# A change to a kernel

A Trainium2 kernel in Tile for eight cores. Each change is traced through the code before it is run; then its result is given, and at the end why.

## The inputs

From the reference program:

~~~python
kernel_name = 'mk_adaln_d1_jaxref_r8_c24b73'
~~~

The reference program's inputs, by name, type and shape, before any split over the cores:

~~~text
L0_attn_x: bfloat16 [4, 512, 256]
L0_attn_wq: bfloat16 [256, 256]
L0_attn_wk: bfloat16 [256, 256]
L0_attn_wv: bfloat16 [256, 256]
L0_attn_wo: bfloat16 [256, 256]
L0_ffn_gate_w: bfloat16 [32, 256]
L0_ffn_gate_up_proj: bfloat16 [32, 192, 256]
L0_ffn_down_proj: bfloat16 [32, 256, 96]
L0_ffn_shared_gate_w: bfloat16 [512, 256]
L0_ffn_shared_up_w: bfloat16 [512, 256]
L0_ffn_shared_down_w: bfloat16 [256, 512]
L0_ffn_shared_expert_gate_w: bfloat16 [1, 256]
L0_c: bfloat16 [4, 256]
L0_wmod: bfloat16 [256, 1536]
~~~

## The kernel

This version passes the check below.

~~~python
import concourse.bass as bass
import concourse.tile as tile
from concourse import mybir
from concourse.masks import make_identity
AF = mybir.ActivationFunctionType
ALU = mybir.AluOpType
AX = mybir.AxisListType
ET = mybir.EngineType
BF = mybir.dt.bfloat16
F32 = mybir.dt.float32
I32 = mybir.dt.int32
HEADROOM = 80.0
MAX_SPREAD = 148.0
FLAG_BITS = 0x3F7D70A4
EARLY = 3
GROUPS = [list(range(8))]
SIDES = ("left", "right")
def input_shard_spec():
    allc = ("core_a", "core_b", "hbm")
    return {
        "L0_attn_x": (("core_a", "core_b"), None, None),
        "L0_c": (("core_a", "core_b"), None),
        "L0_ffn_gate_up_proj": (allc, None, None),
        "L0_ffn_down_proj": (allc, None, None),
        "L0_ffn_shared_gate_w": (allc, None),
        "L0_ffn_shared_up_w": (allc, None),
        "L0_ffn_shared_down_w": (None, allc),
    }
def kernel(tc, ins, outs):
    nc = tc.nc
    x = ins["L0_attn_x"]
    wq, wk, wv, wo = (ins["L0_attn_w" + s] for s in "qkvo")
    gw = ins["L0_ffn_gate_w"]
    gu = ins["L0_ffn_gate_up_proj"]
    dn = ins["L0_ffn_down_proj"]
    sgw, suw, sdw = ins["L0_ffn_shared_gate_w"], ins["L0_ffn_shared_up_w"], ins["L0_ffn_shared_down_w"]
    segw = ins["L0_ffn_shared_expert_gate_w"]
    cin, wmod = ins["L0_c"], ins["L0_wmod"]
    out = outs[0]
    import contextlib
    with contextlib.ExitStack() as st:
        man = contextlib.ExitStack()
        man.enter_context(tc.manual_schedule(engines={ET.PE, ET.Activation, ET.DVE, ET.Pool}))
        cp = st.enter_context(tc.tile_pool(name="const", bufs=1))
        wp = st.enter_context(tc.tile_pool(name="work", bufs=2))
        pa = st.enter_context(tc.tile_pool(name="pacc", bufs=2, space=bass.MemoryType.PSUM))
        pt = st.enter_context(tc.tile_pool(name="ptp", bufs=2, space=bass.MemoryType.PSUM))
        pbx = [contextlib.ExitStack() for _ in range(2)]
        pbs = [pbx[i].enter_context(tc.tile_pool(name=f"pbig{i}", bufs=1, space=bass.MemoryType.PSUM, side=SIDES[i])) for i in range(2)]
        pms = [None, None]
        def to_moe(i):
            pbx[i].close()
            pms[i] = st.enter_context(tc.tile_pool(name=f"pmoe{i}", bufs=2, space=bass.MemoryType.PSUM, side=SIDES[i]))
        def big(i):
            return pbs[i % 2].tile([128, 1024], F32, name="big", tag="big")
        def acc():
            return pa.tile([128, 512], F32, name="acc", tag="acc")
        def tp(shape, dt):
            return pt.tile(shape, dt, name="tp", tag="tp")
        x_sb = cp.tile([128, 4, 256], BF, name="x_sb")
        xv = x[0].rearrange("(t p) d -> p t d", p=128)
        nc.sync.dma_start(out=x_sb[:, 0:2], in_=xv[:, 0:2])
        nc.scalar.dma_start(out=x_sb[:, 2:4], in_=xv[:, 2:4])
        w_sb = {nm: cp.tile([128, 2, 256], BF, name="w_sb_" + nm) for nm in "kqvo"}
        def wload(eng, nm, w):
            eng.dma_start(out=w_sb[nm][:], in_=w.rearrange("(b p) i -> p b i", p=128))
        cT = cp.tile([128, 2], BF, name="cT")
        nc.scalar.dma_start(out=cT[:], in_=cin[0].rearrange("(k p) -> p k", p=128))
        wload(nc.sync, "k", wk)
        wload(nc.scalar, "q", wq)
        wm = cp.tile([128, 2, 1536], BF, name="wm")
        wmv = wmod.rearrange("(k p) j -> p k j", p=128)
        gu_sb = cp.tile([128, 6, 256], BF, name="gu_sb")
        nc.sync.dma_start(out=wm[:, :, 0:512], in_=wmv[:, :, 0:512])
        nc.sync.dma_start(out=gu_sb[:], in_=gu.rearrange("e n d -> (e n) d").rearrange("(j p) d -> p j d", p=128))
        wload(nc.sync, "v", wv)
        dn_sb = cp.tile([128, 4, 2, 96], BF, name="dn_sb")
        nc.sync.dma_start(out=dn_sb[:].rearrange("p e b f -> p (e b) f"),
                          in_=dn.rearrange("e n d -> (e n) d").rearrange("(j p) d -> p j d", p=128))
        nc.sync.dma_start(out=wm[:, :, 512:1536], in_=wmv[:, :, 512:1536])
        sh_sb = cp.tile([128, 256], BF, name="sh_sb")
        nc.sync.dma_start(out=sh_sb[0:64], in_=sgw[:, :])
        nc.sync.dma_start(out=sh_sb[64:128], in_=suw[:, :])
        sd_sb = cp.tile([128, 2, 64], BF, name="sd_sb")
        nc.sync.dma_start(out=sd_sb[:], in_=sdw.rearrange("(b p) f -> p b f", p=128))
        gw_sb = cp.tile([33, 256], BF, name="gw_sb")
        nc.sync.dma_start(out=gw_sb[0:32], in_=gw[:, :])
        nc.sync.dma_start(out=gw_sb[32:33], in_=segw[:, :])
        wload(nc.sync, "o", wo)
        pid_sp = nc.sync.partition_id()
        own_sp = pid_sp % 2
        x_own = cp.tile([128, 2, 256], BF, name="x_own")
        nc.sync.dma_start(out=x_own[:], in_=x[0, bass.ds(own_sp * 256, 256), :].rearrange("(t p) d -> p t d", p=128))
        own_pe = nc.tensor.partition_id() % 2
        own_off = own_pe * 256
        wz = cp.tile([128, 512], BF, name="wz")
        ws = cp.tile([128, 1], F32, name="ws")
        wqT = cp.tile([128, 2, 16, 32], BF, name="wqT")
        wkT = cp.tile([128, 2, 16, 32], BF, name="wkT")
        identf = cp.tile([128, 128], F32, name="identf")
        ident = cp.tile([128, 128], BF, name="ident")
        mhalf = cp.tile([128, 4], F32, name="mhalf")
        ones16 = cp.tile([128, 1], F32, name="ones16")
        head = cp.tile([128, 1], F32, name="head")
        hmask = cp.tile([128, 4, 32], BF, name="hmask")
        bones = cp.tile([128, 80], F32, name="bones")
        bo4 = cp.tile([128, 4], F32, name="bo4")
        vaug = cp.tile([128, 4, 16, 17], BF, name="vaug")
        sel = cp.tile([128, 9, 128], BF, name="sel")
        modB = cp.tile([128, 6], F32, name="modB")
        gb = cp.tile([128, 256], F32, name="gb")
        gbr = cp.tile([128, 256], F32, name="gbr")
        gbm = cp.tile([128, 256], F32, name="gbm")
        gbn = cp.tile([128, 256], F32, name="gbn")
        screp = cp.tile([128, 2, 128], BF, name="screp")
        woT = cp.tile([128, 2, 256], BF, name="woT")
        gwf = cp.tile([128, 256], BF, name="gwf")
        cbs = [cp.tile([128, 128], BF, name=f"cb{t}") for t in range(2)]
        sdd = cp.tile([128, 2, 2, 64], BF, name="sdd")
        gwT = cp.tile([128, 2, 33], BF, name="gwT")
        gs_sb = cp.tile([128, 4, 4, 128], BF, name="gs_sb")
        ds_sb = cp.tile([128, 4, 256], BF, name="ds_sb")
        mv = cp.tile([128, 4, 2], F32, name="mv")
        h_tok = cp.tile([128, 4, 256], BF, name="h_tok")
        rstd = cp.tile([128, 4], F32, name="rstd")
        vcp, acp, gcp = nc.vector.tensor_copy, nc.scalar.copy, nc.gpsimd.tensor_copy
        def warm(n, cols=512):
            p = pt.tile([128, 512], F32, name="tp", tag="tp")
            for _ in range(n):
                nc.tensor.matmul(p[:, 0:cols], wz[:, 0:128], wz[:, 0:cols], start=True, stop=True)
        nc.vector.memset(wz[:], 0.0)
        nc.scalar.activation(ws[:], wz[:, 0:1], AF.Tanh)
        make_identity(nc, identf[:])
        nc.gpsimd.memset(mhalf[:], -0.5)
        nc.gpsimd.memset(bones[:], 0.0)
        nc.gpsimd.memset(hmask[:], 0.0)
        warm(6)
        nc.vector.memset(wkT[:], 0.0)
        nc.vector.memset(wqT[:], 0.0)
        qM = cp.tile([128, 2, 4, 4, 128], BF, name="qM")
        nc.gpsimd.memset(qM[:, 0, 2:4], 0.0)
        nc.gpsimd.memset(qM[:, 1], 0.0)
        bst = [cp.tile([128, 6], F32, name=f"bst{i}") for i in range(4)]
        def bn(i):
            nc.vector.bn_stats(bst[i][:], x_sb[:, i, :])
        def aggr(i):
            nc.vector.bn_aggr(mv[:, i, :], bst[i][:])
        def rs(i):
            nc.vector.tensor_scalar(rstd[:, i:i + 2], mv[:, i:i + 2, 1], 1e-5, None, op0=ALU.add)
            nc.gpsimd.tensor_tensor(rstd[:, i:i + 2], rstd[:, i:i + 2], mhalf[:, 0:2], op=ALU.pow)
        def norm(i):
            nc.vector.tensor_scalar(h_tok[:, i, :], x_sb[:, i, :], mv[:, i, 0:1], rstd[:, i:i + 1],
                                    op0=ALU.subtract, op1=ALU.mult)
        def wtr(nm, alloc=None):
            p = (alloc or tp)([128, 2, 256], BF)
            for k in range(2):
                for b in range(2):
                    nc.tensor.transpose(p[:, k, b * 128:(b + 1) * 128], w_sb[nm][:, b, k * 128:(k + 1) * 128], ident[:])
            return p
        def wev(p, dst, padded, engs):
            for k in range(2):
                if padded:
                    engs[k](dst[:, k, :, 0:16], p[:, k, :].rearrange("p (h d) -> p h d", d=16))
                else:
                    engs[k](dst[:, k, :], p[:, k, :])
        vcp(ident[:], identf[:])
        bn(0)
        bn(1)
        aggr(0)
        bn(2)
        aggr(1)
        rs(0)
        bn(3)
        aggr(2)
        aggr(3)
        rs(2)
        nc.vector.tensor_reduce(ones16[:], identf[:, 16:128:32], axis=AX.X, op=ALU.add)
        nc.vector.tensor_reduce(bo4[:], identf[:].rearrange("p (g r) -> p g r", g=4)[:, :, 0:16], axis=AX.X, op=ALU.add)
        nc.vector.tensor_scalar(head[:], ones16[:], HEADROOM, None, op0=ALU.mult)
        hc = cp.tile([128, 2], F32, name="hc")
        nc.vector.tensor_scalar(hc[:], cT[:], 0.5, None, op0=ALU.mult)
        thc = cp.tile([128, 2], F32, name="thc")
        nc.scalar.activation(thc[:], cT[:], AF.Tanh, scale=0.5)
        norm(0)
        norm(1)
        sc = cp.tile([128, 2], BF, name="sc")
        nc.vector.scalar_tensor_tensor(sc[:], thc[:], 1.0, hc[:], op0=ALU.add, op1=ALU.mult)
        wev(wtr("k"), wkT, True, (acp, acp))
        wev(wtr("q"), wqT, True, (acp, acp))
        norm(2)
        norm(3)
        modA = cp.tile([128, 4], F32, name="modA")
        pmA = tp([128, 4], F32)
        for q in range(2):
            for b in range(2):
                for k in range(2):
                    nc.tensor.matmul(pmA[:, 2 * q + b:2 * q + b + 1], wm[:, k, q * 256 + b * 128:q * 256 + b * 128 + 128],
                                     sc[:, k:k + 1], start=k == 0, stop=k == 1)
        vcp(modA[:, 0:2], pmA[:, 0:2])
        nc.vector.tensor_scalar(modA[:, 2:4], pmA[:, 2:4], 1.0, None, op0=ALU.add)
        vcp(hmask[:, :, 16], bo4[:])
        vcp(bones[:].rearrange("p (b r) -> p b r", r=20)[:, :, 0:4], bo4[:].unsqueeze(1).to_broadcast([128, 4, 4]))
        mine = [cp.tile([128, 3, 2, 128], BF, name=f"mine{k}") for k in range(2)]
        mine_d = cp.tile([128, 768], BF, name="mine_d")
        mine_s = cp.tile([128, 512], BF, name="mine_s")
        every = [cp.tile([128, 8, 768], BF, name=f"every{k}") for k in range(2)]
        every_d = cp.tile([128, 8, 768], BF, name="every_d")
        every_s = cp.tile([128, 8, 512], BF, name="every_s")
        def gutr(k):
            p = tp([128, 768], BF)[:] if k else pa.tile([128, 1024], BF, name="acc", tag="acc")[:, 0:768]
            for j in range(6):
                nc.tensor.transpose(p[:, j * 128:(j + 1) * 128], gu_sb[:, j, k * 128:(k + 1) * 128], ident[:])
            return p.rearrange("p (e g f c) -> p g f e c", e=4, g=2, f=3)
        def guev(p, k, g, cpy):
            cpy(mine[k][:, :, g, :].rearrange("p f (e c) -> p f e c", e=4), p[:, g])
        def spread(f, dst, src):
            with tc.collective(replica_groups=GROUPS, shared_outs=[dst[:]], sems=1, stream="w%d" % f) as cc:
                (recv,) = cc.sems
                inc = cc.remote_dma_broadcast_einops(dst[:], src, remote_sem=recv, repeat="R p f -> S p R f")
                cc.wait_inc(recv, inc, acquire=[dst[:]])
        hT = cp.tile([128, 2, 512], BF, name="hT")
        hb = [pbs[i].tile([128, 2048], BF, name="big", tag="big") for i in range(2)]
        hp = [hb[k][:, 0:512] for k in range(2)]
        def htr(i):
            for k in range(2):
                nc.tensor.transpose(hp[k][:, i * 128:(i + 1) * 128], h_tok[:, i, k * 128:(k + 1) * 128], ident[:])
        wvT = cp.tile([128, 2, 256], BF, name="wvT")
        dcp = cp.tile([128, 2, 3, 4, 32], BF, name="dcp")
        for i in range(4):
            htr(i)
        nc.vector.tensor_scalar(hT[:, 0, :], hp[0], modA[:, 2:3], modA[:, 0:1], op0=ALU.mult, op1=ALU.add)
        nc.scalar.activation(hT[:, 1, :], hp[1], AF.Identity, scale=modA[:, 3:4], bias=modA[:, 1:2])
        hold = {}
        pmS = cp.tile([128, 6], F32, name="pmS")
        def mod_a(qi):
            misc, q = hold["misc"], (3, 4, 2)[qi]
            for b in range(2):
                for k in range(2):
                    nc.tensor.matmul(misc[:, 2 * qi + b:2 * qi + b + 1], wm[:, k, q * 256 + b * 128:q * 256 + b * 128 + 128],
                                     sc[:, k:k + 1], start=k == 0, stop=k == 1)
        def mod_ev():
            vcp(pmS[:], hold["misc"][:, 0:6])
        def gwt_pe():
            for k in range(2):
                nc.tensor.matmul(hold["misc"][:, 64 + 33 * k:97 + 33 * k], gwf[:, k * 128:(k + 1) * 128], ident[:, 0:33], start=True, stop=True)
        def gwt_dve():
            vcp(gwT[:].rearrange("p k e -> p (k e)"), hold["misc"][:, 64:130])
        def gb_pe():
            p = hold["gb"] = acc()[:, 0:256]
            for k in range(2):
                nc.tensor.matmul(p, screp[:, k, :], wm[:, k, 1280:1536], start=k == 0, stop=k == 1)
        def gb_act():
            acp(gbr[:], hold["gb"])
        def mod_dve():
            sg = cp.tile([128, 2], F32, name="sga")
            mg = cp.tile([128, 2], F32, name="mga")
            src = pmS[:, 4:6]
            nc.vector.tensor_scalar(sg[:], src, 0.0, 2.0, op0=ALU.is_ge, op1=ALU.mult)
            nc.vector.tensor_scalar(mg[:], src, 0.25, None, op0=ALU.max)
            vcp(modB[:, 0:2], pmS[:, 0:2])
            nc.vector.scalar_tensor_tensor(mg[:], src, -1.0, mg[:], op0=ALU.mult, op1=ALU.max)
            nc.vector.tensor_scalar(modB[:, 2:4], pmS[:, 2:4], 1.0, None, op0=ALU.add)
            nc.vector.scalar_tensor_tensor(modB[:, 4:6], sg[:], -1.0, mg[:], op0=ALU.add, op1=ALU.mult)
            for b in range(2):
                nc.vector.tensor_scalar(w_sb["o"][:, b, :], w_sb["o"][:, b, :], modB[:, 4 + b:5 + b], None, op0=ALU.mult)
        nc.gpsimd.memset(vaug[:, :, :, 16:17], 1.0)
        kT = cp.tile([128, 4, 512], BF, name="kT")
        qT = cp.tile([128, 4, 256], BF, name="qT")
        kab = cp.tile([128, 4], F32, name="kab")
        ksum = cp.tile([128, 4], F32, name="ksum")
        qab = cp.tile([128, 4, 256], BF, name="qab")
        ubd = cp.tile([128, 4, 128], BF, name="ubd")
        def kproj(b, p):
            for k in range(2):
                nc.tensor.matmul(p, wkT[:, k, 4 * b:4 * b + 4, :].rearrange("p h d -> p (h d)"), hT[:, k, :], start=k == 0, stop=k == 1)
        def kevac(b, p, on_act):
            if on_act:
                nc.scalar.activation(kT[:, b, :], p, AF.Identity, bias=ones16[:], accum_out=ksum[:, b:b + 1])
            else:
                nc.vector.tensor_scalar(kT[:, b, :], p, ones16[:], 0.0, op0=ALU.add, op1=ALU.add, accum_out=ksum[:, b:b + 1])
        def kmax_r(b, eng=nc.vector):
            eng.tensor_reduce(kab[:, b:b + 1], kT[:, b, :], axis=AX.X, op=ALU.max, apply_absolute_value=True)
        def kmax_p(b, p):
            nc.vector.tensor_reduce(kab[:, b:b + 1], p, axis=AX.X, op=ALU.max, apply_absolute_value=True)
        def kmax_u(b):
            nc.vector.tensor_scalar(ubd[:, b, :], hmask[:].rearrange("p g r -> p (g r)"), kab[:, b:b + 1], -1.0, op0=ALU.mult, op1=ALU.mult)
        def kmax(b):
            kmax_r(b)
            kmax_u(b)
        pq = {}
        def qproj(b, slot):
            for k in range(2):
                nc.tensor.matmul(pq[b], wqT[:, k, 4 * b:4 * b + 4, :].rearrange("p h d -> p (h d)"),
                                 hT[:, k, bass.ds(own_off, 256)], start=slot == 0 and k == 0, stop=k == 1, skip_group_check=True)
        def qabs(b, src, n=1):
            nc.scalar.activation(qab[:, b:b + n, :].rearrange("p b q -> p (b q)"), src, AF.Abs)
        def bound(b):
            nc.tensor.matmul(pq[b], ubd[:, b, :], qab[:, b, :], start=False, stop=True, skip_group_check=True)
        def vproj(i2):
            p = tp([128, 2, 256], F32)
            for j in range(2):
                i = 2 * i2 + j
                for k in range(2):
                    nc.tensor.matmul(p[:, j, :], hT[:, k, i * 128:(i + 1) * 128], wvT[:, k, :], start=k == 0, stop=k == 1)
            return p
        def vevac(i2, p, cpy):
            cpy(vaug[:, 2 * i2:2 * i2 + 2, :, 0:16], p[:].rearrange("p t (h d) -> p t h d", d=16))
        units = [(t, b, gp) for t in range(2) for b in range(4) for gp in range(2)]
        sbuf = {}
        pv = {}
        def masked(u):
            return u >= 4
        def qmask(t, b, cpy=gcp, gs=range(4)):
            for g in gs:
                cpy(qM[32 * g:32 * g + 32, t, b, g, :], qT[32 * g:32 * g + 32, b, t * 128:(t + 1) * 128])
        def scores(u, s):
            t, b, gp = units[u]
            for kt in range(4):
                if masked(u):
                    nc.tensor.matmul(s[:, kt * 256:(kt + 1) * 256], kT[:, b, kt * 128:(kt + 1) * 128],
                                     qM[:, t, b, 2 * gp:2 * gp + 2, :].rearrange("p g q -> p (g q)"), start=True, stop=True)
                    continue
                for j in range(2):
                    g = 2 * gp + j
                    nc.tensor.matmul(s[:, j * 512 + kt * 128:j * 512 + (kt + 1) * 128],
                                     kT[32 * g:32 * g + 32, b, kt * 128:(kt + 1) * 128],
                                     qT[32 * g:32 * g + 32, b, t * 128:(t + 1) * 128], start=True, stop=True)
        def weigh(u, s, pr):
            nc.scalar.activation(pr[:], s[:], AF.Exp)
        def values(u, pr):
            t, b, gp = units[u]
            for j in range(2):
                h = 4 * b + 2 * gp + j
                for kt in range(4):
                    o = kt * 256 + j * 128 if masked(u) else j * 512 + kt * 128
                    nc.tensor.matmul(pv[t][:, h * 17:h * 17 + 17], pr[:, o:o + 128], vaug[:, kt, h, :], start=kt == 0, stop=kt == 3)
        prs = {}
        def expo(u):
            prs[u] = wp.tile([128, 1024], BF, name="pr", bufs=10)
            weigh(u, sbuf[u], prs[u])
        def snext(u, busy=0):
            sbuf[u] = big(u)
            if busy:
                nc.tensor.matmul(sbuf[u][:, 0:busy], wz[:, 0:128], wz[:, 0:busy], start=True, stop=True)
            scores(u, sbuf[u])
        def dum(t):
            if t not in pv:
                pv[t] = acc()
            for _ in range(2):
                nc.tensor.matmul(pv[t][:, 272:512], wz[:, 0:128], wz[:, 0:240], start=True, stop=True)
        def val(u):
            if units[u][0] not in pv:
                pv[units[u][0]] = acc()
            values(u, prs[u])
        def unit(u):
            expo(u)
            if u + 2 < len(units):
                snext(u + 2)
            val(u)
        def qevac(b, on_act=False):
            if on_act:
                nc.scalar.activation(qT[:, b, :], pq[b], AF.Identity, bias=head[:])
            else:
                nc.vector.tensor_scalar(qT[:, b, :], pq[b], head[:], None, op0=ALU.add)
        bonesv = bones[:, 0:64].rearrange("p (b h) -> p b h", h=16)
        kbd = cp.tile([128, 4, 128], BF, name="kbd")
        kmean = cp.tile([128, 4], F32, name="kmean")
        nmx = cp.tile([128, 1], F32, name="nmx")
        bnd = cp.tile([1, 1], F32, name="bnd")
        def check_a(part):
            if part == 0:
                nc.vector.tensor_scalar(kmean[:], ksum[:], 0.0, None, op0=ALU.max)
                nc.vector.scalar_tensor_tensor(kmean[:], ksum[:], -1.0, kmean[:], op0=ALU.mult, op1=ALU.max)
            else:
                nc.vector.scalar_tensor_tensor(kmean[:], kmean[:], 1.0 / 512.0, kab[:], op0=ALU.mult, op1=ALU.add)
                nc.vector.scalar_tensor_tensor(kbd[:, :, 0:16], bonesv, 1.0 / MAX_SPREAD, kmean[:].unsqueeze(2).to_broadcast([128, 4, 16]), op0=ALU.mult, op1=ALU.mult)
        def check_b():
            pc = hold["misc"]
            for b in range(4):
                nc.tensor.matmul(pc[:, 256:512], kbd[:, b], qab[:, b, :], start=b == 0, stop=b == 3)
        def check_m():
            nc.vector.tensor_reduce(nmx[:], hold["misc"][:, 256:512], axis=AX.X, op=ALU.max)
        def check_c():
            nc.tensor.matmul(hold["misc"][:, 16:32], nmx[:].to_broadcast([128, 128]), identf[:, 0:16], start=True, stop=True)
        def check_d():
            nc.vector.tensor_reduce(bnd[:], hold["misc"][0:1, 16:32], axis=AX.X, op=ALU.max)
        def rest_a_pe():
            pd = hold["pd"] = tp([128, 768], BF)
            for f in range(3):
                for b in range(2):
                    nc.tensor.transpose(pd[:, f * 256 + b * 128:f * 256 + (b + 1) * 128], dcp[:, b, f].rearrange("p e c -> p (e c)"), ident[:])
        def rest_a_dve():
            vcp(mine_d[:], hold["pd"][:])
        def rest_b_pe():
            ps = hold["ps"] = tp([128, 512], BF)
            for k in range(2):
                nc.tensor.transpose(ps[:, k * 128:(k + 1) * 128], sh_sb[:, k * 128:(k + 1) * 128], ident[:])
            for b in range(2):
                nc.tensor.transpose(ps[:, 256 + b * 128:256 + (b + 1) * 128], sdd[:, b].rearrange("p a f -> p (a f)"), ident[:])
        def rest_b_dve():
            vcp(mine_s[:], hold["ps"][:])
        def wo_pe():
            hold["wo"] = wtr("o")
        def wo_dve():
            wev(hold["wo"], woT, False, (vcp, vcp))
        def gate_b():
            nc.gpsimd.tensor_scalar(gbn[:], gbr[:], 0.0, -0.5, op0=ALU.is_ge, op1=ALU.add)
            nc.gpsimd.tensor_tensor(gbm[:], gbr[:], gbn[:], op=ALU.mult)
            nc.gpsimd.tensor_scalar(gbm[:], gbm[:], 0.125, 4.0, op0=ALU.max, op1=ALU.mult)
        def gate_c():
            nc.gpsimd.tensor_tensor(gb[:], gbm[:], gbn[:], op=ALU.mult)
        ds_g = cp.tile([128, 4, 256], BF, name="ds_g")
        def gated(gi):
            f, half = gi // 2, gi % 2
            w = every_d[:, half * 4:half * 4 + 4, f * 256:f * 256 + 256] if gi < 6 else ds_sb[:]
            nc.gpsimd.tensor_tensor(w if gi < 6 else ds_g[:], w, gb[:].unsqueeze(1).to_broadcast([128, 4, 256]), op=ALU.mult)
        for b in range(2):
            gcp(dcp[:, b], dn_sb[:, :, b, :].rearrange("p e (f c) -> p f e c", f=3))
        nc.gpsimd.memset(gwf[:], 0.0)
        nc.gpsimd.memset(sel[:], 0.0)
        gcp(gwf[0:33], gw_sb[:])
        for a in range(2):
            gcp(sdd[:, :, a, :], sd_sb[:])
        for t in range(2):
            nc.gpsimd.memset(cbs[t][:], 0.0)
        nc.gpsimd.memset(kbd[:], 0.0)
        gcp(screp[:], sc[:].unsqueeze(2).to_broadcast([128, 2, 128]))
        def kp(b):
            pk = tp([128, 512], F32)
            kproj(b, pk[:])
            return pk
        gp0 = gutr(0)
        pk0 = kp(0)
        q0 = acc()
        pq[0] = q0[:, 0:256]
        qproj(0, 0)
        for g in range(2):
            guev(gp0, 0, g, vcp)
        spread(0, every[0], mine[0][:].rearrange("p f g c -> p (f g c)"))
        kmax_p(0, pk0[:])
        qabs(0, pq[0])
        kmax_u(0)
        kevac(0, pk0[:], True)
        pk1 = kp(1)
        kmax_p(1, pk1[:])
        q1 = acc()
        pq[1] = q1[:, 0:256]
        qproj(1, 0)
        bound(0)
        pk2 = kp(2)
        qevac(0)
        kmax_u(1)
        qabs(1, pq[1])
        kevac(1, pk1[:], True)
        snext(0)
        snext(1)
        bound(1)
        pwv = wtr("v")
        q2 = acc()
        pq[2], pq[3] = q2[:, 0:256], q2[:, 256:512]
        qproj(2, 0)
        qproj(3, 1)
        kevac(2, pk2[:], False)
        expo(0)
        qevac(1)
        kmax_r(2)
        kmax_u(2)
        wev(pwv, wvT, False, (vcp, vcp))
        qabs(2, q2[:], 2)
        pk3 = kp(3)
        snext(2)
        bound(2)
        pv0_ = vproj(0)
        qevac(2)
        qmask(0, 2)
        qmask(1, 0)
        kevac(3, pk3[:], False)
        kmax_r(3)
        kmax_u(3)
        check_a(0)
        check_a(1)
        expo(1)
        snext(3)
        expo(2)
        vevac(0, pv0_, acp)
        pv1_ = vproj(1)
        hold["misc"] = acc()
        snext(4)
        bound(3)
        qevac(3)
        qmask(0, 3, vcp, (0, 1))
        qmask(0, 3, gcp, (2, 3))
        for b in range(1, 4):
            qmask(1, b)
        for qi in range(3):
            mod_a(qi)
        gwt_pe()
        expo(3)
        snext(5)
        check_b()
        check_m()
        expo(4)
        snext(6)
        gp1 = gutr(1)
        check_c()
        vevac(1, pv1_, vcp)
        check_d()
        expo(5)
        for g in range(2):
            guev(gp1, 1, g, vcp)
        spread(3, every[1], mine[1][:].rearrange("p f g c -> p (f g c)"))
        snext(7)
        expo(6)
        for u in range(2):
            val(u)
        fl = nc.values_load(bnd[0:1, 0:1].bitcast(I32), engines=[ET.PE, ET.DVE, ET.Activation], skip_runtime_bounds_check_because="bits of a float >= 0, only compared")
        for u in range(2, EARLY):
            val(u)
        nmz = cp.tile([128, 2, 4, 4, 32], BF, name="nmz")
        keep = cp.tile([128, 1], F32, name="keep")
        with tc.If(fl > FLAG_BITS), nc.allow_low_precision(reason="the row max may be rounded to bf16"):
            nc.vector.memset(nmz[:], 0.0)
            nc.vector.tensor_scalar(keep[:], ones16[:], -1.0, 1.0, op0=ALU.mult, op1=ALU.add)
            for t in range(2):
                for b in range(4):
                    for g in range(4):
                        s = sbuf[6 + g // 2][:, 512 * (g % 2):512 * (g % 2) + 512]
                        nc.tensor.matmul(s, qT[32 * g:32 * g + 16, b, t * 128:(t + 1) * 128], kT[32 * g:32 * g + 16, b, :], start=True, stop=True)
                        nc.vector.tensor_reduce(nmz[:, t, b, g, 16:17], s, axis=AX.X, op=ALU.max, negate=True)
            for t in range(2):
                for b in range(4):
                    s = sbuf[6 + b % 2][:, 0:128]
                    nc.tensor.matmul(s, nmz[:, t, b].rearrange("p g r -> p (g r)"), ident[:], start=True, stop=True)
                    nc.vector.scalar_tensor_tensor(qT[:, b, t * 128:(t + 1) * 128], qT[:, b, t * 128:(t + 1) * 128], keep[:], s,
                                                   op0=ALU.mult, op1=ALU.add)
            for t in range(2):
                for b in range(4):
                    if t or b > 1:
                        qmask(t, b, vcp)
            for u in range(7):
                scores(u, sbuf[6 + u % 2])
                weigh(u, sbuf[6 + u % 2], prs[u])
            for u in range(EARLY):
                values(u, prs[u])
            scores(7, sbuf[7])
        gcp(sel[0:32, 0:8].rearrange("p r (e f) -> p (r e) f", f=32), ident[0:32, 0:32].unsqueeze(2).to_broadcast([32, 32, 32]))
        nc.gpsimd.memset(sel[32:33, 8], 1.0)
        esv = every_s[:].rearrange("p (s a) f -> p s a f", a=2)
        def relayout():
            for a in range(2):
                gcp(gs_sb[:, :, :, 64 * a:64 * a + 64], esv[:, :, a, 0:256].rearrange("p s (c f) -> p s c f", f=64))
            for a in range(2):
                gcp(ds_sb[64 * a:64 * a + 64], esv[64 * a:64 * a + 64, :, a, 256:512])
        x1 = [cp.tile([128, 256], F32, name=f"x1_{t}") for t in range(2)]
        state = [{}, {}]
        def wtile(t, shape, dt, nm):
            state[t][nm] = wp.tile(shape, dt, name=nm)
            return state[t][nm]
        def pvv(t):
            return pv[t][:, 0:272].rearrange("p (h d) -> p h d", d=17)
        def dve0r(t):
            rz = wtile(t, [128, 16, 1], F32, "rz")
            nc.vector.reciprocal(rz[:], pvv(t)[:, :, 16:17])
        def dve0m(t):
            at = wtile(t, [128, 16, 16], BF, "at")
            nc.vector.tensor_tensor(at[:], pvv(t)[:, :, 0:16], state[t]["rz"][:].to_broadcast([128, 16, 16]), op=ALU.mult)
        def dve0(t):
            dve0r(t)
            dve0m(t)
        def pe0(t):
            p = state[t]["p"] = pa.tile([128, 2, 128], BF, name="acc", tag="acc") if t else tp([128, 2, 128], BF)
            for k in range(2):
                nc.tensor.transpose(p[:, k, :], state[t]["at"][:].rearrange("p h d -> p (h d)")[:, k * 128:(k + 1) * 128], ident[:])
        def dve1(t):
            vcp(wtile(t, [128, 2, 128], BF, "atT")[:], state[t]["p"][:])
        def pe1(t):
            p = state[t]["p"] = tp([128, 256], F32)
            for k in range(2):
                nc.tensor.matmul(p[:], state[t]["atT"][:, k, :], woT[:, k, :], start=k == 0, stop=k == 1)
        def dve2(t):
            nc.vector.tensor_tensor(x1[t][:], state[t]["p"][:], x_own[:, t, :], op=ALU.add)
            b6 = wtile(t, [128, 6], F32, "b6")
            mv2 = wtile(t, [128, 2], F32, "mv2")
            nc.vector.bn_stats(b6[:], x1[t][:])
            nc.vector.bn_aggr(mv2[:], b6[:])
            rs2 = wtile(t, [128, 1], F32, "rs2")
            nc.vector.tensor_scalar(rs2[:], mv2[:, 1:2], 1e-5, None, op0=ALU.add)
            nc.gpsimd.tensor_tensor(rs2[:], rs2[:], mhalf[:, 0:1], op=ALU.pow)
        def dve3(t):
            h2 = wtile(t, [128, 256], F32, "h2")
            nc.vector.tensor_scalar(h2[:], x1[t][:], state[t]["mv2"][:, 0:1], state[t]["rs2"][:], op0=ALU.subtract, op1=ALU.mult)
        def pe3(t):
            p = state[t]["p"] = tp([128, 2, 128], F32)
            for k in range(2):
                nc.tensor.transpose(p[:, k, :], state[t]["h2"][:, k * 128:(k + 1) * 128], identf[:])
        def dve4(t):
            p = state[t]["p"]
            h2T = wtile(t, [128, 2, 128], BF, "h2T")
            h2L = wtile(t, [128, 2, 128], BF, "h2L")
            h2Tf = wtile(t, [128, 2, 128], F32, "h2Tf")
            for k in range(2):
                if t:
                    nc.scalar.activation(h2Tf[:, k, :], p[:, k, :], AF.Identity, scale=modB[:, 2 + k:3 + k], bias=modB[:, k:k + 1])
                else:
                    nc.vector.tensor_scalar(h2Tf[:, k, :], p[:, k, :], modB[:, 2 + k:3 + k], modB[:, k:k + 1], op0=ALU.mult, op1=ALU.add)
            (acp if t else vcp)(h2T[:], h2Tf[:])
        def dve4l(t):
            nc.vector.tensor_tensor(state[t]["h2L"][:], state[t]["h2Tf"][:], state[t]["h2T"][:], op=ALU.subtract)
        def pe4h(t):
            pl = state[t]["p5"] = tp([128, 33], F32)
            for k in range(2):
                nc.tensor.matmul(pl[:], state[t]["h2T"][:, k, :], gwT[:, k, :], start=k == 0, stop=False)
        def pe4l(t):
            for k in range(2):
                nc.tensor.matmul(state[t]["p5"][:], state[t]["h2L"][:, k, :], gwT[:, k, :], start=False, stop=k == 1)
        def pe4(t):
            pe4h(t)
            pe4l(t)
        def dve5a(t):
            pl = state[t]["p5"]
            m8 = wtile(t, [128, 8], F32, "m8")
            nc.vector.max(m8[:], pl[:, 0:32])
            nm = wtile(t, [128, 1], F32, "nm")
            nc.vector.tensor_scalar(nm[:], m8[:, 0:1], -0.5 if t else -1.0, None, op0=ALU.mult)
        def soft(t, part):
            st_ = state[t]
            pl, m8, nm = st_["p5"], st_["m8"], st_["nm"]
            if part == 0:
                ex = wtile(t, [128, 32], F32, "ex")
                z = wtile(t, [128, 1], F32, "z")
                tg = wtile(t, [128, 1], F32, "tg")
                if t:
                    nc.scalar.activation(ex[:], pl[:, 0:32], AF.Tanh, scale=0.5, bias=nm[:])
                else:
                    nc.scalar.activation(ex[:], pl[:, 0:32], AF.Exp, bias=nm[:], accum_out=z[:])
                nc.scalar.activation(tg[:], pl[:, 32:33], AF.Tanh, scale=0.5)
                if t:
                    dn1 = wtile(t, [128, 32], F32, "dn1")
                    nc.vector.tensor_scalar(dn1[:], ex[:], -1.0, 1.0, op0=ALU.mult, op1=ALU.add)
            elif part == 1 and t:
                nc.vector.reciprocal(st_["dn1"][:], st_["dn1"][:])
            elif part == 2 and t:
                nc.vector.scalar_tensor_tensor(st_["ex"][:], st_["ex"][:], 1.0, st_["dn1"][:], op0=ALU.add, op1=ALU.mult, accum_out=st_["z"][:])
            elif part == 3:
                em = wtile(t, [128, 32], F32, "em")
                s4 = wtile(t, [128, 1], F32, "s4")
                nc.vector.scalar_tensor_tensor(em[:], pl[:, 0:32], m8[:, 3:4], st_["ex"][:], op0=ALU.is_ge, op1=ALU.mult, accum_out=s4[:])
                cb = state[t]["cb"] = cbs[t]
                nc.vector.tensor_scalar(cb[:, 32:33], st_["tg"][:], 1.0, 0.5, op0=ALU.add, op1=ALU.mult)
            elif part == 4:
                den = wtile(t, [128, 1], F32, "den")
                nc.vector.tensor_scalar(den[:], st_["z"][:], 1e-20, st_["s4"][:], op0=ALU.mult, op1=ALU.add)
            elif part == 5:
                nc.vector.reciprocal(st_["den"][:], st_["den"][:])
            elif part == 6:
                nc.vector.tensor_scalar(st_["cb"][:, 0:32], st_["em"][:], st_["den"][:], None, op0=ALU.mult)
        def dve5b(t):
            for part in range(7):
                soft(t, part)
        def pe5(t):
            p = state[t]["p"] = tp([128, 128], BF)
            nc.tensor.transpose(p[:], state[t]["cb"][:], ident[:])
        def dve6(t):
            vcp(wtile(t, [128, 128], BF, "cbT")[:], state[t]["p"][:])
        def w_pe(t, c):
            if "wt" not in state[t]:
                wtile(t, [128, 9, 128], BF, "wt")
            r0, n = 4 * c, (4, 4, 1)[c]
            p = state[t]["wp", c] = tp([128, n, 128], F32)
            for r in range(n):
                nc.tensor.matmul(p[:, r, :], sel[:, r0 + r, :], state[t]["cbT"][:], start=True, stop=True)
        def w_ev(t, c):
            r0, n = 4 * c, (4, 4, 1)[c]
            acp(state[t]["wt"][:, r0:r0 + n, :], state[t]["wp", c][:])
        gus, hhs = {}, {}
        y = {}
        def gate_up(t, gi, gs=(0, 1)):
            f, half = gi // 2, gi % 2
            h2T = state[t]["h2T"]
            for g in gs:
                s = gus[t, gi, g] = pms[G.index((t, gi)) % 2].tile([128, 512], F32, name="gu", tag="gu")
                for r4 in range(4):
                    for k in range(2):
                        if gi < 6:
                            lw = every[k][:, half * 4 + r4, f * 256 + g * 128:f * 256 + (g + 1) * 128]
                        else:
                            lw = gs_sb[:, r4, 2 * k + g, :]
                        nc.tensor.matmul(s[:, r4 * 128:(r4 + 1) * 128], lw, h2T[:, k, :], start=k == 0, stop=k == 1)
        aas, bbs = {}, {}
        def silu(t, gi):
            aas[t, gi] = wp.tile([128, 512], BF, name="aa", bufs=3)
            nc.scalar.activation(aas[t, gi][:], gus[t, gi, 0][:], AF.Silu)
        def glu_b(t, gi):
            bbs[t, gi] = wp.tile([128, 512], BF, name="bb", bufs=3)
            nc.vector.tensor_tensor(bbs[t, gi][:], aas[t, gi][:], gus[t, gi, 1][:], op=ALU.mult)
        def glu_h(t, gi):
            half = gi % 2
            wt = state[t]["wt"]
            hh = wp.tile([128, 4, 128], BF, name="hh", bufs=3)
            wsl = wt[:, half * 4:half * 4 + 4, :] if gi < 6 else wt[:, 8:9, :].to_broadcast([128, 4, 128])
            nc.vector.tensor_tensor(hh[:], bbs[t, gi][:].rearrange("p (r q) -> p r q", r=4), wsl, op=ALU.mult)
            hhs[t, gi] = hh
        def glu_aw(t, gi):
            aw = aas[t, gi, 1] = wp.tile([128, 4, 128], BF, name="aw", bufs=1)
            nc.vector.tensor_tensor(aw[:], aas[t, gi][:].rearrange("p (r q) -> p r q", r=4),
                                    state[t]["wt"][:, 8:9, :].to_broadcast([128, 4, 128]), op=ALU.mult)
        def glu_hw(t, gi):
            aw = aas[t, gi, 1]
            hh = hhs[t, gi] = wp.tile([128, 4, 128], BF, name="hh", bufs=3)
            for r in range(2):
                nc.vector.tensor_tensor(hh[:, 2 * r:2 * r + 2, :], aw[:, 2 * r:2 * r + 2, :],
                                        gus[t, gi, 1][:, 256 * r:256 * r + 256].rearrange("p (r q) -> p r q", r=2), op=ALU.mult)
        def down(t, gi):
            f, half = gi // 2, gi % 2
            def rw(r4, lo, hi):
                return every_d[:, half * 4 + r4, f * 256 + lo:f * 256 + hi] if gi < 6 else (ds_g if t else ds_sb)[:, r4, lo:hi]
            if t and gi > 2:
                if gi == 3:
                    y["h"] = [acc(), tp([128, 512], F32)]
                for c in range(2):
                    for r4 in range(4):
                        nc.tensor.matmul(y["h"][c][:, 0:128], hhs[t, gi][:, r4, :], rw(r4, c * 128, c * 128 + 128),
                                         start=(gi == 3 and r4 == 0), stop=(gi == 6 and r4 == 3))
                return
            if t not in y:
                y[t] = acc()
            for r4 in range(4):
                nc.tensor.matmul(y[t][:, 0:256], hhs[t, gi][:, r4, :], rw(r4, 0, 256),
                                 start=(gi == 0 and r4 == 0), stop=(gi == (2 if t else 6) and r4 == 3))
        outv = out.rearrange("b s d -> (b s) d").rearrange("(r a p) d -> a p r d", r=8, a=2, p=128)
        def accum(t):
            yo = wp.tile([128, 256], F32, name="yo")
            nc.vector.tensor_tensor(yo[:], y[t][:, 0:256], gb[:], op=ALU.mult)
            return yo
        def share(om, oe, parts):
            n = 128 // parts
            sl = [slice(c * n, c * n + n) for c in range(parts)]
            with tc.collective(replica_groups=GROUPS, shared_outs=[oe[v] for v in sl], sems=parts, stream="o%d" % parts) as cc:
                incs = [cc.remote_dma_broadcast_einops(oe[v], om[v], remote_sem=r, repeat="R p f -> S p R f")
                        for v, r in zip(sl, cc.sems)]
                for v, r, inc in zip(sl, cc.sems, incs):
                    cc.wait_inc(r, inc, acquire=[oe[v]])
        om = [cp.tile([128, 256], BF, name=f"om{t}") for t in range(2)]
        oe = [cp.tile([128, 8, 256], BF, name=f"oe{t}") for t in range(2)]
        def finish0():
            nc.gpsimd.tensor_tensor(om[0][:], accum(0)[:], x1[0][:], op=ALU.add)
            share(om[0], oe[0], 1)
            for r0, r1 in ((0, 3), (3, 6), (6, 8)):
                nc.sync.dma_start(out=outv[0][:, r0:r1], in_=oe[0][:, r0:r1])
        def partial():
            nc.gpsimd.tensor_tensor(x1[1][:], accum(1)[:], x1[1][:], op=ALU.add)
        def finish1():
            cs = [slice(c * 128, c * 128 + 128) for c in range(2)]
            for c in range(2):
                nc.vector.tensor_tensor(om[1][:, cs[c]], y["h"][c][:, 0:128], x1[1][:, cs[c]], op=ALU.add)
            share(om[1], oe[1], 4)
            for c in range(4):
                (nc.sync, nc.scalar)[c % 2].dma_start(out=outv[1][32 * c:32 * c + 32], in_=oe[1][32 * c:32 * c + 32])
        def run(t, *fs):
            for f in fs:
                f(t)
        snext(8)
        expo(7)
        mod_ev()
        gwt_dve()
        mod_dve()
        for u in range(EARLY, 6):
            val(u)
        snext(9)
        expo(8)
        val(6)
        val(7)
        wo_pe()
        snext(10)
        expo(9)
        dve0(0)
        wo_dve()
        run(0, pe0, dve1)
        snext(11)
        expo(10)
        run(0, pe1)
        run(0, dve2)
        val(8)
        snext(12)
        expo(11)
        val(9)
        rest_a_pe()
        rest_a_dve()
        spread(1, every_d, mine_d[:])
        run(0, dve3)
        snext(13)
        expo(12)
        val(10)
        snext(14)
        expo(13)
        run(0, pe3, dve4, dve4l)
        val(11)
        snext(15)
        expo(14)
        G = [(t, g) for t in range(2) for g in range(7)]
        to_moe(0)
        val(12)
        val(13)
        expo(15)
        to_moe(1)
        val(14)
        gate_up(0, 0, (0,))
        run(0, pe4, dve5a)
        dve5b(0)
        gate_up(0, 0, (1,))
        gate_up(0, 1)
        gb_pe()
        val(15)
        silu(0, 0)
        silu(0, 1)
        run(1, dve0r)
        run(0, pe5, dve6)
        rest_b_pe()
        w_pe(0, 0)
        w_ev(0, 0)
        gb_act()
        glu_b(0, 0)
        rest_b_dve()
        spread(2, every_s, mine_s[:])
        gate_b()
        gate_up(0, 2)
        silu(0, 2)
        w_pe(0, 1)
        w_ev(0, 1)
        run(1, dve0m)
        run(1, pe0)
        glu_h(0, 0)
        N = len(G)
        for i, (t, g) in enumerate(G):
            nx = G[i + 2] if i + 2 < N else None
            if i == 0:
                gate_up(0, 3, (0,))
                down(t, g)
            elif i == 1:
                gate_up(0, 3, (1,))
            elif i == 6:
                gate_up(*nx)
                down(t, g)
                run(1, pe5, dve6)
                gate_up(*G[i + 3], (0,))
            elif i == 7:
                gate_up(*nx, (1,))
                gate_up(*G[i + 3], (0,))
            elif i == 8:
                gate_up(*nx, (1,))
            elif i == 4:
                gate_up(*nx)
                run(1, pe4)
            elif i == N - 3:
                gate_up(*nx, (1,))
            elif nx:
                gate_up(*nx)
            if nx and i != N - 3 and i:
                silu(*nx)
            if i == 0:
                w_pe(0, 2)
                w_ev(0, 2)
            if i == N - 4:
                gate_up(*G[N - 1], (0,))
                silu(*G[N - 1])
            if i + 1 == N - 1:
                glu_aw(*G[i + 1])
                glu_hw(*G[i + 1])
            elif i + 1 < N:
                if i != 1:
                    glu_b(*G[i + 1])
                if i == 0:
                    run(1, dve1, pe1)
                if i == 3:
                    run(1, dve4l)
                if i == 4:
                    run(1, dve5a)
                if i == 5:
                    soft(1, 3)
                    soft(1, 4)
                if i == N - 4:
                    partial()
                if i == 6:
                    w_pe(1, 0)
                    w_ev(1, 0)
                glu_h(*G[i + 1])
            if i == 1:
                run(1, dve3)
            if i == 4:
                for part in range(3):
                    soft(1, part)
            if i == 7:
                finish0()
            if i == 5:
                soft(1, 5)
                soft(1, 6)
            if i == 0:
                glu_b(0, 2)
                run(1, dve2)
            if i != 6 and i:
                down(t, g)
            if i == 2:
                run(1, pe3, dve4)
            if i in (3, 4, 5):
                gated(i)
            if i == 8:
                gated(6)
            if i == 1:
                relayout()
                gate_c()
            if i == 6 or i == 8:
                w_pe(1, i // 2 - 2)
                w_ev(1, i // 2 - 2)
            if i == N - 1:
                finish1()
        man.close()
~~~

## The check

Each version is built for the chip and then run in the instruction-level simulator with its race detector on. The run must end, and the outputs must be finite and agree with the reference within bounds. A version can fail by a data race, a semaphore race, a deadlock, NaN or inf, wrong values, a read of memory that it has not written, or a refusal by the build. The simulator fills memory that was never written with NaN and refuses most reads of bytes that still belong to an earlier tile. Tile gives a tile its slot at its first write; tiles of one tag take their slots in the order in which the code first writes them, while other ready work may be reordered; a deadlock over slots is found when the kernel is built.

## Change 1, to the kernel above

~~~diff
--- before.py
+++ after.py
@@ -502,6 +502,7 @@
         expo(4)
         snext(6)
         gp1 = gutr(1)
+        val(0)
         check_c()
         vevac(1, pv1_, vcp)
         check_d()
@@ -511,7 +512,7 @@
         spread(3, every[1], mine[1][:].rearrange("p f g c -> p (f g c)"))
         snext(7)
         expo(6)
-        for u in range(2):
+        for u in range(1, 2):
             val(u)
         fl = nc.values_load(bnd[0:1, 0:1].bitcast(I32), engines=[ET.PE, ET.DVE, ET.Activation], skip_runtime_bounds_check_because="bits of a float >= 0, only compared")
         for u in range(2, EARLY):
~~~

### Trace

1. The diff, hunk by hunk.
 - Hunk 1 adds `val(0)` between `gp1 = gutr(1)` and `check_c()`. It touches `pv[0]` (tag `acc`, pool `pacc`, two slots), `prs[0]`, and `vaug`.
 - Hunk 2 turns `for u in range(2)` into `for u in range(1, 2)`, so the later place runs only `val(1)`. No semaphore, shape or pool size is altered.

2. What does the added call execute? `if units[u][0] not in pv: pv[units[u][0]] = acc()` runs for t = 0, then `values(0, prs[0])`. `units[0]` is (0, 0, 0) and `masked(0)` is false.
 - First trip: j=0, h=0, kt=0, columns `pr[:, 0:128]`, rhs `vaug[:, 0, 0, :]`, output `pv[0][:, 0:17]`, start true.
 - Middle trip: j=0, kt=2, `pr[:, 256:384]`, rhs `vaug[:, 2, 0, :]`, accumulating.
 - Last trip: j=1, h=1, kt=3, `pr[:, 896:1024]`, rhs `vaug[:, 3, 1, :]`, output `pv[0][:, 17:34]`, stop true.
 Eight matmuls in all, over all four key tiles.

3. Does the earlier `acc()` block on a slot? Tag `acc` is first written in the order `gutr(0)`, `q0`, `q1`, `q2`, `misc`, `pv[0]`. `gutr(1)` takes the `tp` tag instead. With two slots, `misc` follows `q1`, whose last reader is `qevac(1)`, and `pv[0]` follows `q2`. The last reader of `q2` is `qevac(3)`, written before `expo(3)` and thus ahead of the new call. `misc` keeps its own slot until `gwt_dve()`. The order of first writes on this tag is also unchanged, since no other `acc()` lies between the two places. No cycle over slots arises.

4. Does the new group disturb `misc`? A starting matmul clears written-bits across a whole 2 KiB bank, per the Trainium skill's PSUM page. `pv[0]` is a [128, 512] F32 tile, 2048 bytes, exactly one bank, and `misc` lies in the other. `check_c()` then writes `misc[:, 16:32]` with its own start. The bits of `pv[0]` are not cleared by it.

5. Is `prs[0]` ready? `expo(0)` stands far above, right after `kevac(2, pk2[:], False)`, and writes all 1024 columns by Exp. `pr` has ten slots, so unit 0's tile is intact. This operand is sound.

6. Who has written `vaug` by then? The lines are:
 - `nc.gpsimd.memset(vaug[:, :, :, 16:17], 1.0)`, which covers only the 17th column of each head;
 - `vevac(0, pv0_, acp)`, which writes `vaug[:, 0:2, :, 0:16]`, before the new call;
 - `vevac(1, pv1_, vcp)`, which writes `vaug[:, 2:4, :, 0:16]`.
 The third stands two lines after the new call: `gp1 = gutr(1)`, `val(0)`, `check_c()`, `vevac(1, pv1_, vcp)`.

7. Could something else supply key tiles 2 and 3 earlier? `vaug` comes from the `const` pool as a single tile and is named in no other writing line. `vproj(1)` leaves its result only in the PSUM tile `pv1_`. Hence at kt=2 and kt=3, 16 of the 17 columns of the rhs have no writer in program order.

8. Could the scheduler put the evacuation first? Dependencies follow the traced order of accesses, so `vevac(1)` is a later write after this read: it is made to wait for the matmul, not the reverse. PE and DVE also lie in `manual_schedule`. The matmul at j=0, kt=2 therefore reads 16 unwritten columns on every schedule.

9. Would a later recompute hide it? The `tc.If(fl > FLAG_BITS)` block reruns `values(u, prs[u])` for u below 3, but only if the flag exceeds the limit, and only after the bad read has happened. Otherwise columns 0:16 and 17:33 of `pv[0]` carry NaN into `dve0m(0)`. The moved loop itself is complete: trips 1, then 2, then the `EARLY` to 6 range, so no unit is dropped.

10. Weighing: slots, banks and `prs[0]` close. The read of `vaug[:, 2:4, 0:2, 0:16]` ahead of its only writer is certain and comes first. Its contents would be the simulator's NaN fill, so a NaN report is the close alternative label; the root event is the read of memory never written. The forecast is a failure at that read.

Verdict before the run: it reads memory that it has not written, or goes out of bounds (chance of passing: 3 in 100).

### Result

The version read memory that it had not written, or went out of bounds.

~~~text
concourse.bass_interp.WorkerFailure: Worker process crashed during simulation: 1 (exit code 1), 2 (exit code 1), 3 (exit code 1), 4 (exit code 1), 5 (exit code 1), 6 (exit code 1), 7 (exit code 1), 8 (exit code 1)
Worker 1 raised RuntimeError: Attempt to read data for sbuf tensor vaug_160 (id: 31) accessed memory that's partially uninitialized
(The other workers' errors are in this exception's `raised`, and on stderr.)
~~~

## Trying a fix

Steps 6 to 8 found this fault. The message's partially uninitialized `vaug_160` is the `vaug` tile: the new `val(0)` reads key tiles 2 and 3 before `vevac(1, pv1_, vcp)`. The repair must place that evacuation first while keeping unit 0 early.

~~~diff
--- before.py
+++ after.py
@@ -503,7 +503,7 @@
         snext(6)
         gp1 = gutr(1)
-        val(0)
         check_c()
         vevac(1, pv1_, vcp)
+        val(0)
         check_d()
         expo(5)
~~~

With `vevac(1, pv1_, vcp)` traced first, all four key tiles of `vaug` are written before `val(0)`. The new risk is a wait cycle: PE now waits there for the DVE evacuation, but that needs only `vproj(1)`, and `check_c()`, which `check_d()` needs, already precedes it. `pv[0]` still follows `q2`, whose readers are all earlier, and stays in another bank than `misc`. Passing is very likely. Chance of passing: 95 in 100.

The patched version passed the check.

The pass confirms that `val(0)` may run once `vevac(1, pv1_, vcp)` has written key tiles 2 and 3; the patched version was not run on a chip. The patch cures the fault. Unit 0 stays ahead of `expo(5)`, but no longer ahead of the evacuation. Raising the evacuation above `val(0)`, ahead of `check_c()`, would also put the write first. The forecast's "needs only `vproj(1)`" is false: in DVE order it also follows `check_m()`.

## Why change 1 failed

The deciding rule comes from the check: unwritten memory may as a rule not be read. Tile orders accesses as traced, so a write that stands later waits for the read and cannot supply it.

In the passing kernel `val(0)` came after `expo(6)`, hence after both evacuations of `vaug`.

A chip would be harmed too (not run): the values product would use whatever bytes SBUF held, and the result would stand unless the `tc.If(fl > FLAG_BITS)` block recomputed unit 0.

The trace in hindsight. The forecast was right. Steps 6 to 8 decided it.

Step 9 is false in "carry NaN into `dve0m(0)`": the simulator stopped at the read, so no NaN travelled.

Step 4 says `misc` lies in the other bank, which holds: `misc` keeps its own slot until `gwt_dve()`, so `pv[0]`, next in the order that step 3 gives, takes the other of the two slots. The patched version keeps that order and passed.

The result settles the doubt of step 10 between a NaN report and a refused read.

To carry over. When a consumer call is moved earlier, list every writer of each operand by index range, and check that a loop over all tiles finds each tile written before it in traced order.
